# A change to a kernel

A Trainium2 kernel in raw Bass. Each change is traced through the code before it is run; then its result is given, and at the end why.

## The inputs

From the reference program:

~~~python
kernel_name = 'mk_flamingo_gated_d1_seqx_r8_a0ae12'
~~~

The reference program's inputs, by name, type and shape:

~~~text
x: float32 [16, 64, 256]
ctx_2048: float32 [16, 64, 256]
g_xattn: float32 [1]
g_ffn: float32 [1]
L0_xattn_Wq: float32 [64, 64]
L0_xattn_bq: float32 [64]
L0_xattn_Wk: float32 [64, 64]
L0_xattn_bk: float32 [64]
L0_xattn_Wv: float32 [64, 64]
L0_xattn_bv: float32 [64]
L0_xattn_Wo: float32 [64, 64]
L0_xattn_bo: float32 [64]
L0_ffn_w_gating: float32 [2, 256, 1024]
L0_ffn_w_linear: float32 [1024, 256]
~~~

## The kernel

This version passes the check below. Parts that the changes do not touch are left out, as marked.

~~~python
from contextlib import ExitStack
import numpy as np
import concourse.bass as bass
from concourse import mybir
ALU = mybir.AluOpType
ACT = mybir.ActivationFunctionType
AX = mybir.AxisListType
F32 = mybir.dt.float32
BF16 = mybir.dt.bfloat16
I32 = mybir.dt.int32
I16 = mybir.dt.int16
B, CH, T = 16, 64, 256
H, D = 8, 8
HID = 1024
P = 128
TILES = B // 2
UNITS = 2 * H
KC = T // P
EPS = 1e-5
SCORE_SCALE = 1.0 / float(np.sqrt(np.float32(D)))
Q_TERMS = (0, 0, 0, 1, 1, 2)
K_TERMS = (0, 1, 2, 0, 1, 0)
TERMS = len(Q_TERMS)
MAX_ROW = 64
F_CH = HID // P
DIRECT_AT, OUT_AT, TURN_AT, ROTATED_AT, V_AT = 3, 7, 10, 11, 14
PAIRS = F_CH // 2
ROWS = TILES * P
HALF = ROWS // 2
HEAD_ORDER = (0, 2, 4, 6, 1, 3, 5, 7)
E4M3_MAGIC = 1.5 * 2.0 ** 20
E4M3_MIN_NORMAL = 2.0 ** -6
F32_EXPONENT = 0x7F800000
BF16_EXPONENT = 0x7F80
TWO_BF16_ONES = 1.0 + 0x3F80 / 2.0 ** 23
E4M3_MAGIC_BF16 = 1.5 * 2.0 ** 4
def rope_tables():
    theta = (1.0 / np.float32(10000.0) ** (np.arange(0, D // 2, 2, dtype=np.float32) / np.float32(D // 2)))
    angle = np.arange(T, dtype=np.float32)[None, :] * theta.astype(np.float32)[:, None]
    cos, sin = np.ones((D, T), np.float32), np.zeros((D, T), np.float32)
    for d in range(D // 2):
        cos[d] = np.cos(angle[d % 2])
        sin[d] = np.sin(angle[d % 2]) * (-1.0 if d < 2 else 1.0)
    return np.tile(cos, (P // D, 1)), np.tile(sin, (P // D, 1))
def rope_partner():
    d = np.arange(CH) % D
    return np.arange(CH) - d + np.where(d < D // 2, (d + 2) % 4, d)
def flamingo_layer(nc, x, ctx, g_xattn, g_ffn, w_heads, b_heads, wo_bv, w_gating, w_linear, cos_sin, ident, ones, out):
# ... lines 49 to 51 left out
    parts_dram = nc.dram_tensor("parts_dram", (2, 2, P, TERMS, T), BF16, kind="Internal").ap()
    with ExitStack() as stack:
        def sb(name, shape, dt):
            return stack.enter_context(nc.sbuf_tensor(name, shape, dt))
        def sem(name):
            return stack.enter_context(nc.semaphore(name))
# ... lines 58 to 102 left out
        xn_t = sb("xn_t", [P, 2, KC, HALF], BF16)
# ... lines 104 to 106 left out
        w_gate8 = sb("w_gate8", [P, KC * HID], BF16)
        w_up8 = sb("w_up8", [P, KC * HID], BF16)
        w_down8 = sb("w_down8", [P, F_CH * T], BF16)
        gelu_b, up_b = [ctx_sb[:, n * ROWS:(n + 1) * ROWS].bitcast(BF16).rearrange("p (m r) -> p m r", m=2)
                        for n in range(2)]
        act_b = sb("act_b", [P, 2, 2 * HALF], BF16)
        act_pow = sb("act_pow", [P, 2, 2 * HALF], BF16)
        act_sum = sb("act_sum", [P, 2, 2 * HALF], BF16)
        act8 = (q_exp[0], k_exp[0])
        ffn_b = xn_sb[:, 0:TILES * T // 2].bitcast(BF16)
        def bank(name):
            return stack.enter_context(nc.psum_tensor(name, [P, 512], F32))
        exp_ps = [bank(f"exp_ps{n}") for n in range(2)]
        max_ps = [bank(f"max_ps{n}") for n in range(2)]
        pv_ps = [bank(f"pv_ps{n}") for n in range(2)]
        misc_a = bank("misc_a")
        misc_b = bank("misc_b")
        ffn_ps = (max_ps, exp_ps)
        turned_max = [bank[0:2 * UNITS, 0:P // 2].bitcast(BF16) for bank in (misc_b, misc_a)]
        down_banks = (*pv_ps, misc_a, misc_b)
        def pair(buffer, slot):
            return buffer[:, slot]
        def turned_rows(bank):
            return bank[:].bitcast(BF16).rearrange("p (c r) -> p c r", c=KC)
        x_early = sem("x_early")
        x_loaded = sem("x_loaded")
        w_loaded = sem("w_loaded")
        consts_loaded = sem("consts_loaded")
        g_loaded = sem("g_loaded")
        ones_loaded = sem("ones_loaded")
# ... lines 137 to 139 left out
        wts_ready = sem("wts_ready")
# ... lines 141 to 166 left out
        maxrow_ready = sem("maxrow_ready")
# ... lines 168 to 183 left out
        xt_ready = sem("xt_ready")
        up_done = sem("up_done")
        gelu_ready = sem("gelu_ready")
        act_ready = sem("act_ready")
        act8_ready = sem("act8_ready")
        last_act8_ready = sem("last_act8_ready")
        down_done = sem("down_done")
# ... lines 191 to 193 left out
        EARLY = 2
        W_DMAS = 5
        CONST_DMAS = 5
        PARTS_STORED = 6 * 16
        EXPANDED = 3 * 16
        NEWTON_STEPS = 3
        LN_STEPS = 6 + 4 * NEWTON_STEPS
        def wait(eng, s, count):
            if isinstance(count, int) and count <= 0:
                return
            eng.wait_ge(s, count)
        def cols(i, n):
            return bass.ds(i * n, n)
        def run_steps(eng, step):
            def one(k, known):
                step(k, known % 2, *(0 <= known + ahead < TILES for ahead in (3, 2, 1, 0, -1)))
            for k in range(-3, 1):
                one(k, k)
            with eng.Fori(1, TILES - 4, 2) as k:
                one(k, 1)
                one(k + 1, 2)
            for k in range(TILES - 3, TILES):
                one(k, k)
        def is_step(k, *steps):
            return isinstance(k, int) and k in steps
        def rsqrt_start(eng, s, count, moments, norm):
            value, half, y, _ = norm
            eng.tensor_scalar(value, moments, EPS, None, ALU.add).then_inc(s, 1)
            eng.tensor_scalar(half, moments, EPS, -0.5, ALU.add, ALU.mult).then_inc(s, 1)
            eng.wait_ge(s, count + 1)
            eng.tensor_scalar(y.bitcast(I32), value.bitcast(I32), 1, None, ALU.logical_shift_right).then_inc(s, 1)
            eng.wait_ge(s, count + 3)
            eng.tensor_scalar(y.bitcast(I32), y.bitcast(I32), -1.0, float(0x5F3759DF), ALU.mult, ALU.add).then_inc(s, 1)
        def rsqrt_newton(eng, s, count, norm):
            _, half, y, work = norm
            eng.wait_ge(s, count)
            if y.shape[1] == 1:
                eng.scalar_tensor_tensor(work, y, y, half, ALU.mult, ALU.mult).then_inc(s, 1)
                eng.wait_ge(s, count + 1)
            else:
                eng.tensor_tensor(work, y, y, ALU.mult).then_inc(s, 1)
                eng.wait_ge(s, count + 1)
                count += 1
                eng.tensor_tensor(work, work, half, ALU.mult).then_inc(s, 1)
                eng.wait_ge(s, count + 1)
            eng.scalar_tensor_tensor(y, work, 1.5, y, ALU.add, ALU.mult).then_inc(s, 1)
        def round_hidden(eng, m, ready):
            eng.wait_ge(act_ready, 4 * m + 4)
            at = m % PAIRS * 2 * HALF
            eng.tensor_tensor(act8[m // PAIRS][:, at:at + 2 * HALF], act_sum[:, m % 2], act_pow[:, m % 2],
                              ALU.subtract).then_inc(ready, 1)
        def store(eng, s, b):
            eng.dma_start(out_tiles[s][:, 2 * b:2 * b + 2, :], x_sb[64 * s:64 * s + 64, 2 * b * T:(2 * b + 2) * T]
                          .rearrange("c (i t) -> c i t", t=T)).then_inc(out_stored, 16)
        block = stack.enter_context(nc.Block())
        @block.sync
        def _(sp):
            def load_tiles(dst, src, first, last, loaded):
                for s in range(2):
                    sp.dma_start(dst[64 * s:64 * s + 64, first * T:last * T].rearrange("c (i t) -> c i t", t=T),
                                 src[s][:, first:last, :]).then_inc(loaded, 16)
# ... lines 255 to 263 left out
            def fetch_ctx(i, p):
                wait(sp, v_done, i - 1)
                for s in range(2):
                    src = ctx_tiles[s][:, bass.ds(i, 1), :].rearrange("c i t -> c (i t)")
                    sp.dma_start(ctx_v[p][64 * s:64 * s + 64, :], src).then_inc(ctx_v_loaded[p], 16)
            def max_trip(i, p, s):
                sp.wait_ge(maxrow_ready, 2 * i + s + 1)
                sp.dma_start(q_exp[p][MAX_ROW:MAX_ROW + 2, s * H * T:(s + 1) * H * T],
                             max_rows[:, s]).then_inc(max_loaded[s], 16)
            def send_out(i, p):
                part_sems = (part0_ready, part1_ready, part2_ready)
                for part, (first, count) in enumerate(((0, 3), (3, 2), (5, 1))):
                    sp.wait_ge(part_sems[part], i + 1)
                    src = parts[:, part:part + 1, 0:T].broadcast_to((P, count, T))
                    sp.dma_start(parts_dram[p, 0][:, first:first + count, :], src).then_inc(parts_stored, 16)
                for first, count in ((0, 3), (3, 2), (5, 1)):
                    sp.dma_start(parts_dram[p, 1][:, first:first + count, :],
                                 parts[:, 0:count, T:2 * T]).then_inc(parts_stored, 16)
# ... lines 282 to 292 left out
            def step(k, par, project, split, maxima, exps, finish):
                if maxima:
                    bring_in(k + 1, 1 - par, 1)
                if exps:
                    max_trip(k, par, 1)
                if split:
                    if is_step(k, -2):
                        sp.wait_ge(zeroed_v, 3)
                        sp.wait_ge(zeroed_p, 3)
                        for p in range(2):
                            sp.dma_start(k_exp[p][MAX_ROW:MAX_ROW + 2, :].bitcast(F32), ones).then_inc(ones_loaded, 16)
                    fetch_ctx(k + 2, par)
                    send_out(k + 2, par)
                    bring_in(k + 2, par, 0)
                if maxima:
                    max_trip(k + 1, 1 - par, 0)
# ... lines 309 to 315 left out
        def _(pool):
# ... lines 317 to 320 left out
            def load_weights(n):
                if n < 2:
                    src = w_gating[n].rearrange("(c p) f -> p c f", p=P)
                    stage = w_stage[n][:].rearrange("p (c f) -> p c f", c=KC)
                else:
                    src = w_linear.rearrange("(f p) t -> p f t", p=P)
                    stage = w_stage[n][:].rearrange("p (f t) -> p f t", t=T)
                pool.dma_start(stage, src).then_inc(wts_loaded[n], 16)
            def half_of(t, c):
                return t[:, c * HID:(c + 1) * HID]
            def add_weights(n, c):
                pool.wait_ge(wts_pow, 2 * n + 2)
                wait(pool, wts_ready, 2 * n)
                nc.gpsimd.tensor_tensor(half_of(w_sum, c), half_of(w_stage[n], c), half_of(w_pow[n], c),
                                        ALU.add).then_inc(wts_sum, 1)
            def round_weights(n, c):
                pool.wait_ge(wts_sum, 2 * n + c + 1)
                nc.gpsimd.tensor_tensor(half_of((w_gate8, w_up8, w_down8)[n], c), half_of(w_sum, c),
                                        half_of(w_pow[n], c), ALU.subtract).then_inc(wts_ready, 1)
            def split_parts(i):
                pool.wait_ge(qk_ready, i + 1)
# ... lines 342 to 349 left out
            def of_both(t):
                return t.rearrange("p (n t) -> p n t", n=2)
            table = [rope_sb[:, n:n + 1, :].broadcast_to((P, 2, T)) for n in range(2)]
            def rotate_by_cos(i):
                pool.wait_ge(rope_done, 4 * i + 2)
                wait(pool, qk_ready, i)
                nc.gpsimd.tensor_tensor(of_both(by_cos[:]), of_both(rope_a[:]), table[0],
                                        ALU.mult).then_inc(cos_done, 1)
            def rotate_by_sin(i):
                pool.wait_ge(rope_done, 4 * i + 4)
                nc.gpsimd.tensor_tensor(of_both(by_sin[:]), of_both(rope_b[:]), table[1],
                                        ALU.mult).then_inc(sin_done, 1)
                wait(pool, left_ready, i)
                wait(pool, part0_ready, i)
                pool.wait_ge(cos_done, i + 1)
                pool.wait_ge(sin_done, i + 1)
                nc.gpsimd.tensor_tensor(qk[:], by_cos[:], by_sin[:], ALU.add).then_inc(qk_ready, 1)
            norm2_ap = [n[:] for n in norm2]
            def second_newton(i):
                _, half, y, work = norm2_ap
                for n in range(NEWTON_STEPS):
                    base = LN_STEPS * i + 6 + 4 * n
                    pool.wait_ge(ln2, base)
                    nc.gpsimd.tensor_tensor(work, y, y, ALU.mult).then_inc(ln2, 1)
                    pool.wait_ge(ln2, base + 1)
                    nc.gpsimd.tensor_tensor(work, work, half, ALU.mult).then_inc(ln2, 1)
                    pool.wait_ge(ln2, base + 2)
                    nc.gpsimd.tensor_tensor(work, work, one_and_half[:], ALU.add).then_inc(ln2, 1)
                    pool.wait_ge(ln2, base + 3)
                    nc.gpsimd.tensor_tensor(y, work, y, ALU.mult).then_inc(ln2, 1)
            def residual(i):
                pool.wait_ge(y_ready, i + 1)
                nc.gpsimd.tensor_tensor(x_sb[:, cols(i, T)], x_sb[:, cols(i, T)], attn_y[:],
                                        ALU.add).then_inc(x1_ready, 1)
            def round_second(i):
                pool.wait_ge(xn2_ready, 3 * i + 3)
                wait(pool, xnb_ready, i)
                nc.gpsimd.tensor_tensor(xn2_sum[:], xn2[:], xn2_pow[:], ALU.add).then_inc(xn2_summed, 1)
                pool.wait_ge(xn2_summed, i + 1)
                nc.gpsimd.tensor_tensor(xn_b[:, cols(i, T)], xn2_sum[:], xn2_pow[:],
                                        ALU.subtract).then_inc(xnb_ready, 1)
# ... lines 391 to 394 left out
            def step(k, par, project, split, maxima, exps, finish):
                if is_step(k, TILES - 2):
                    round_weights(1, 0)
                    round_weights(1, 1)
                if is_step(k, TILES - 1):
                    add_weights(2, 0)
                    add_weights(2, 1)
                if split:
                    split_parts(k + 2)
                if is_step(k, TILES - 3):
                    add_weights(1, 0)
                if is_step(k, -1):
                    load_weights(2)
                    add_weights(0, 0)
                    add_weights(0, 1)
                if project:
                    rotate_by_cos(k + 3)
                if is_step(k, -1):
                    round_weights(0, 0)
                if finish:
                    residual(k - 1)
                    second_newton(k - 1)
                if project:
                    rotate_by_sin(k + 3)
                if is_step(k, -1):
                    round_weights(0, 1)
                if is_step(k, TILES - 3):
                    add_weights(1, 1)
                if is_step(k, TILES - 1):
                    round_weights(2, 0)
                if finish:
                    round_second(k - 1)
                if is_step(k, TILES - 1):
                    round_weights(2, 1)
            run_steps(pool, step)
            residual(TILES - 1)
            for m in range(2 * PAIRS - 1):
                round_hidden(pool, m, act8_ready)
                if m == 0:
                    round_second(TILES - 1)
        @block.scalar
        def _(act):
            act.wait_ge(zeroed_v, 1)
            w_blocks = w_proj[:].rearrange("c (n d) -> c n d", d=P)
            for s in range(2):
                act.dma_start(w_blocks[64 * s:64 * s + 64, :, 64 * s:64 * s + 64], w_heads).then_inc(w_loaded, 16)
            for s in range(2):
                act.dma_start(b_proj[64 * s:64 * s + 64, :], b_heads).then_inc(w_loaded, 16)
            act.dma_start(rope_sb[:], cos_sin).then_inc(w_loaded, 16)
            for n, g in enumerate((g_xattn, g_ffn)):
                act.dma_start(gates[:, n:n + 1], g.broadcast_to((P, 1))).then_inc(g_loaded, 16)
# ... lines 446 to 448 left out
            def take_bias():
                act.wait_ge(gates_ready, 1)
                act.wait_ge(bias_done, 1)
                nc.scalar.activation(out_bias[:], misc_b[:, 0:1], ACT.Identity, bias=b_proj[:, 4:5]).then_inc(
                    gates_ready, 1)
                act.wait_ge(gates_ready, 2)
                nc.scalar.activation(gated_bo[:], out_bias[:], ACT.Copy, scale=tanh_g[:, 0:1]).then_inc(
                    gates_ready, 1)
            def take_rope(i, direct):
                src, dst = (misc_b, rope_a) if direct else (misc_a, rope_b)
                act.wait_ge(proj_done, 4 * i + (2 if direct else 4))
                wait(act, cos_done if direct else sin_done, i)
                for n in range(2):
                    b = 2 * n + (0 if direct else 1)
                    nc.scalar.activation(dst[:, n * T:(n + 1) * T], src[:, n * T:(n + 1) * T], ACT.Identity,
                                         bias=b_proj[:, b:b + 1]).then_inc(rope_done, 1)
            def take_v(i, p):
                act.wait_ge(v_done, i + 1)
                wait(act, pv_done, 4 * (i - 1))
                dst = v_ext[p][:].rearrange("p (m b) r -> p m b r", b=2)
                src = misc_b[:, 0:2 * P].rearrange("p (m b d) -> p m b d", b=2, d=D)
                for hl in range(2):
                    nc.scalar.copy(dst[:, :, hl, hl * D:(hl + 1) * D], src[:, :, hl, :]).then_inc(v_ready, 1)
            def take_part0(i):
                act.wait_ge(qk_ready, i + 1)
                wait(act, parts_stored, PARTS_STORED * i)
                wait(act, part2_ready, i)
                nc.scalar.copy(parts[:, 0, :], qk[:]).then_inc(part0_ready, 1)
            def take_part1(i):
                act.wait_ge(left_ready, i + 1)
                nc.scalar.copy(parts[:, 1, :], left1[:]).then_inc(part1_ready, 1)
            def take_y(i):
                act.wait_ge(wo_done, i + 1)
                wait(act, x1_ready, i)
                if is_step(i, 0):
                    act.wait_ge(gates_ready, 3)
                nc.scalar.activation(attn_y[:], misc_a[:, 0:T], ACT.Identity, bias=gated_bo[:],
                                     scale=tanh_g[:, 0:1]).then_inc(y_ready, 1)
            def take_max(i, s):
                act.wait_ge(maxt_done, 2 * i + s + 1)
                wait(act, max_loaded[s], 16 * i)
                nc.scalar.copy(max_rows[:, s], turned_max[s]).then_inc(maxrow_ready, 1)
            def take_turned(n, bank, first, count):
                act.wait_ge(xt_done, n + 1)
                at = slice(first % 4 * P, (first % 4 + count) * P)
                nc.scalar.copy(xn_t[:, first // 4, :, at], turned_rows(bank)[:, :, at]).then_inc(xt_ready, 1)
            def step(k, par, project, split, maxima, exps, finish):
                for u in range(UNITS):
                    if exps:
                        act.wait_ge(scores_done, UNITS * k + u + 1)
                        wait(act, pv_done, 4 * k + u // 4 - 1)
                        nc.scalar.activation(probs[:, u % 8, :], exp_ps[u % 2][:], ACT.Exp,
                                             scale=SCORE_SCALE).then_inc(exp_done, 1)
                    if u == 0 and exps:
                        take_v(k, par)
                    if u == 2 and exps:
                        take_max(k, 1)
                    if u == 1 and split:
                        take_part0(k + 2)
                    if u == 4 and split:
                        take_part1(k + 2)
                    if u == 1 and is_step(k, 0):
                        take_bias()
                    if u == 7 and finish:
                        take_y(k - 1)
                    if u == 10 and maxima:
                        take_max(k + 1, 0)
                    if u == DIRECT_AT + 2 and project:
                        take_rope(k + 3, True)
                    if u == ROTATED_AT + 2 and project:
                        take_rope(k + 3, False)
                    if u == 4 and is_step(k, TILES - 1):
                        take_turned(0, misc_b, 0, 4)
            run_steps(act, step)
            def gelu(j, slot, chunk):
                act.wait_ge(up_done, j + 1)
                at = slice(chunk * HALF, (chunk + 1) * HALF)
                nc.scalar.activation(gelu_b[:, slot, at], ffn_ps[chunk][0][:], ACT.Gelu_apprx_tanh).then_inc(
                    gelu_ready, 1)
                nc.scalar.copy(up_b[:, slot, at], ffn_ps[chunk][1][:]).then_inc(gelu_ready, 1)
            def take_down(b):
                act.wait_ge(down_done, b + 1)
                nc.scalar.copy(ffn_b[:, cols(b, 2 * T)], down_banks[b][:]).then_inc(ffnb_ready, 1)
            for m in range(2 * PAIRS):
                wait(act, act_ready, 4 * (m - 2) + 1)
                for chunk in range(2):
                    gelu(2 * m + chunk, m % 2, chunk)
                    if m == 0 and chunk == 0:
                        take_y(TILES - 1)
                if m == 1:
                    take_turned(1, misc_b, TILES // 2, TILES // 2 - 1)
                if m == PAIRS - 1:
                    take_turned(2, misc_a, TILES - 1, 1)
                if m == PAIRS + 1:
                    take_down(0)
                    take_down(1)
            for b in (2, 3):
                take_down(b)
            for b in (2, 3):
                act.wait_ge(out_ready, b + 1)
                store(act, 1, b)
        @block.vector
        def _(dve):
            nc.vector.memset(w_proj[:], 0.0).then_inc(zeroed_v, 1)
            nc.vector.memset(w_out[:], 0.0).then_inc(zeroed_v, 1)
            def first_norm(first, count, base):
# ... lines 555 to 568 left out
                for i in tiles:
                    nc.vector.tensor_scalar(xn_sb[:, i * T:(i + 1) * T], x_sb[:, i * T:(i + 1) * T],
                                            moments[:, i, 0:1], norm1[2][:, i:i + 1], ALU.subtract,
                                            ALU.mult).then_inc(xn_ready, 1)
                return base
            dve.wait_ge(x_early, 32)
# ... lines 575 to 589 left out
            def max_high(i, s):
                dve.wait_ge(reduced, UNITS * i + H * (s + 1))
                wait(dve, maxt_done, 2 * (i - 1) + s + 1)
                nc.vector.tensor_scalar(max_parts[:, s, 0, :], max_cols[:, s, :], -1.0, None,
                                        ALU.mult).then_inc(maxpart_ready, 1)
            def max_low(i, s):
                dve.wait_ge(maxpart_ready, 4 * i + 2 * s + 1)
                nc.vector.scalar_tensor_tensor(max_parts[:, s, 1, :], max_cols[:, s, :], -1.0, max_parts[:, s, 0, :],
                                               ALU.mult, ALU.subtract).then_inc(maxpart_ready, 1)
            blocks = o_t[:].rearrange("p s t -> p (s t)").rearrange("p (n r) -> p n r", r=32)
            def divide(i, p, part):
                if part == 0:
                    dve.wait_ge(pv_done, 4 * (i + 1))
                    nc.vector.transpose(o_t[:].rearrange("p s t -> p (s t)"), pv_ps[p][:]).then_inc(ot_ready, 1)
                if part == 1:
                    dve.wait_ge(ot_ready, i + 1)
                    nc.vector.reciprocal(inv_sum[:], blocks[:, :, 16:18]).then_inc(inv_ready, 1)
                if part == 2:
                    dve.wait_ge(inv_ready, i + 1)
                    heads = blocks[:, :, 0:16].rearrange("p n (b d) -> p n b d", b=2)
                    inv = inv_sum[:].rearrange("p n (b o) -> p n b o", o=1).broadcast_to((P, 2 * T // 32, 2, D))
                    nc.vector.tensor_tensor(heads, heads, inv, ALU.mult).then_inc(scaled, 1)
                if part == 3:
                    dve.wait_ge(scaled, i + 1)
                    wait(dve, wo_done, i)
                    nc.vector.transpose(o_norm[:].rearrange("p s t -> p (s t)"),
                                        o_t[:].rearrange("p s t -> p (s t)")).then_inc(onorm_ready, 1)
            def second_stats(i):
                dve.wait_ge(x1_ready, i + 1)
                nc.vector.bn_stats(stats2[:], x_sb[:, cols(i, T)]).then_inc(ln2, 1)
            def second_moments(i):
                dve.wait_ge(ln2, LN_STEPS * i + 1)
                nc.vector.memset(norm2[3][:], 0.0)
                nc.vector.bn_aggr(moments2[:], stats2[:]).then_inc(ln2, 1)
            def second_guess(i):
                dve.wait_ge(ln2, LN_STEPS * i + 2)
                rsqrt_start(dve, ln2, LN_STEPS * i + 2, moments2[:, 1:2], [n[:] for n in norm2])
            def second_apply(i, steps=LN_STEPS):
                dve.wait_ge(ln2, LN_STEPS * i + steps)
                wait(dve, xnb_ready, i)
                nc.vector.tensor_scalar(xn2[:], x_sb[:, cols(i, T)], moments2[:, 0:1], norm2[2][:], ALU.subtract,
                                        ALU.mult).then_inc(xn2_ready, 1)
            def second_powers(i, part):
                dve.wait_ge(xn2_ready, 3 * i + 1 + part)
                if part == 0:
                    nc.vector.tensor_scalar(xn2_pow[:].bitcast(I32), xn2[:].bitcast(I32), F32_EXPONENT, None,
                                            ALU.bitwise_and).then_inc(xn2_ready, 1)
                else:
                    nc.vector.tensor_scalar(xn2_pow[:], xn2_pow[:], E4M3_MAGIC, E4M3_MAGIC * E4M3_MIN_NORMAL,
                                            ALU.mult, ALU.max).then_inc(xn2_ready, 1)
            def weight_powers(n):
                power = w_pow[n][:]
                dve.wait_ge(wts_loaded[n], 16)
                nc.vector.tensor_scalar(power.bitcast(I32), w_stage[n][:].bitcast(I32), F32_EXPONENT, None,
                                        ALU.bitwise_and).then_inc(wts_pow, 1)
                dve.wait_ge(wts_pow, 2 * n + 1)
                nc.vector.tensor_scalar(power, power, E4M3_MAGIC, E4M3_MAGIC * E4M3_MIN_NORMAL, ALU.mult,
                                        ALU.max).then_inc(wts_pow, 1)
            def step(k, par, project, split, maxima, exps, finish):
                for u in range(UNITS):
                    if maxima:
                        i = k + 1
                        s, h = u // H, u % H
                        dve.wait_ge(max_done, UNITS * i + u + 1)
                        if h == 0:
                            wait(dve, maxpart_ready, 4 * (i - 1) + 2 * s + 2)
                        nc.vector.tensor_reduce(max_cols[:, s, 2 * h:2 * h + 2],
                                                max_ps[u % 2][:].rearrange("p (c t) -> p c t", c=KC),
                                                AX.X, ALU.max).then_inc(reduced, 1)
                    if u == 0 and exps:
                        max_low(k, 1)
                    if u == 0 and is_step(k, TILES - 1):
                        weight_powers(2)
                    if u in (2, 3, 4, 5) and finish:
                        divide(k - 1, 1 - par, u - 2)
                    if u == 8 and maxima:
                        max_high(k + 1, 0)
                    if u == 9 and maxima:
                        max_low(k + 1, 0)
                    if u == 9 and finish:
                        second_stats(k - 1)
                    if u == 10 and finish:
                        second_moments(k - 1)
                    if u == 11 and finish:
                        second_guess(k - 1)
                    if u == 14 and finish:
                        second_apply(k - 1)
                    if u == 15 and finish:
                        second_powers(k - 1, 0)
                    if u == 15 and maxima:
                        max_high(k + 1, 1)
                    if u == 15 and finish:
                        second_powers(k - 1, 1)
                if is_step(k, -2):
                    weight_powers(0)
                    weight_powers(1)
            run_steps(dve, step)
            for part in range(4):
                divide(TILES - 1, 1, part)
            def hidden(m, slot):
                product, power = pair(act_b, slot), pair(act_pow, slot)
                dve.wait_ge(gelu_ready, 4 * m + 4)
                nc.vector.tensor_tensor(product, pair(gelu_b, slot), pair(up_b, slot), ALU.mult).then_inc(act_ready, 1)
                dve.wait_ge(act_ready, 4 * m + 1)
                wait(dve, act8_ready, m - 1)
                nc.vector.tensor_scalar(power.bitcast(I16), product.bitcast(I16), BF16_EXPONENT, None,
                                        ALU.bitwise_and).then_inc(act_ready, 1)
                dve.wait_ge(act_ready, 4 * m + 2)
                nc.vector.tensor_scalar(power, power, E4M3_MAGIC_BF16, E4M3_MAGIC_BF16 * E4M3_MIN_NORMAL, ALU.mult,
                                        ALU.max).then_inc(act_ready, 1)
                dve.wait_ge(act_ready, 4 * m + 3)
                nc.vector.tensor_tensor(pair(act_sum, slot), product, power, ALU.add).then_inc(act_ready, 1)
            def output(b):
                dve.wait_ge(ffnb_ready, b + 1)
                nc.vector.scalar_tensor_tensor(x_sb[:, cols(b, 2 * T)], ffn_b[:, cols(b, 2 * T)], tanh_g[:, 1:2],
                                               x_sb[:, cols(b, 2 * T)], ALU.mult, ALU.add).then_inc(out_ready, 1)
            for m in range(2 * PAIRS):
                hidden(m, m % 2)
                if m == 0:
                    last = TILES - 1
                    second_stats(last)
                    second_moments(last)
                    second_guess(last)
                    for n in range(NEWTON_STEPS):
                        rsqrt_newton(dve, ln2, LN_STEPS * last + 6 + 2 * n, [n[:] for n in norm2])
                    second_apply(last, 6 + 2 * NEWTON_STEPS)
                    second_powers(last, 0)
                    second_powers(last, 1)
                if m in (PAIRS + 1, PAIRS + 2):
                    output(m - PAIRS - 1)
            round_hidden(dve, 2 * PAIRS - 1, last_act8_ready)
            output(2)
            output(3)
        @block.tensor
        def _(pe):
            pe.wait_ge(w_loaded, 16 * W_DMAS)
            def project_bias():
                pe.wait_ge(consts_loaded, 16 * CONST_DMAS)
                pe.wait_ge(v_ready, 2)
                for s in range(2):
                    mm = nc.tensor.matmul(misc_b[64 * s:64 * s + 64, 0:1], w_o, bv_sb, start=True, stop=True)
                mm.then_inc(bias_done, 1)
            def project_part(i, direct, of_k):
                dst, n = (misc_b, 0) if direct else (misc_a, 1)
                if of_k:
                    pe.wait_ge(ctx_early if is_step(i, *range(EARLY)) else ctx_loaded, 32)
                    nc.tensor.matmul(dst[:, T:2 * T], w_proj[:, (2 + n) * P:(3 + n) * P], ctx_sb[:, cols(i, T)],
                                     start=True, stop=True).then_inc(proj_done, 1)
# ... lines 738 to 741 left out
            def project_v(i, p):
                pe.wait_ge(ctx_v_loaded[p], 16 * (i - p) + 32)
                for c in range(KC):
                    mm = nc.tensor.matmul(misc_b[:, c * P:(c + 1) * P], ctx_v[p][:, c * P:(c + 1) * P],
                                          w_proj[:, 4 * P:5 * P],
                                          start=True, stop=True)
                mm.then_inc(v_done, 1)
            def maximum_scores(i, p, u):
                wait(pe, reduced, UNITS * i + u - 1)
                for c in range(KC):
                    mm = nc.tensor.matmul(max_ps[u % 2][:, c * T:(c + 1) * T],
                                          q_exp[p][:, u * T + c * P:u * T + (c + 1) * P],
                                          k_exp[p][:, u * T:(u + 1) * T], start=True, stop=True)
                mm.then_inc(max_done, 1)
            def scores(i, p, u):
                wait(pe, exp_done, UNITS * i + u - 1)
                at = (u // H * H + HEAD_ORDER[u % H]) * T
                for c in range(KC):
                    mm = nc.tensor.matmul(exp_ps[u % 2][:, c * T:(c + 1) * T], k_exp[p][:, at + c * P:at + (c + 1) * P],
                                          q_exp[p][:, at:at + T], start=True, stop=True)
                mm.then_inc(scores_done, 1)
            def weigh(i, p, n):
                s, hl = n // 2, n % 2
                pe.wait_ge(exp_done, UNITS * i + 4 * n + 4)
                if n == 0:
                    pe.wait_ge(v_ready, 2 * (i + 1))
                    wait(pe, ot_ready, i - 1)
                for c in range(KC):
                    for g in range(4):
                        mm = nc.tensor.matmul(pv_ps[p][32 * g:32 * g + 32, s * T:(s + 1) * T],
                                              v_ext[p][:, (c * 2 + s) * H + 2 * g + hl, :],
                                              probs[:, (4 * n + g) % 8, c * T:(c + 1) * T],
                                              start=(hl == 0 and c == 0), stop=(hl == 1 and c == KC - 1))
                mm.then_inc(pv_done, 1)
            def turn_maxima(i, s):
                if is_step(i, 0) and s == 0:
                    pe.wait_ge(zeroed_v, 10)
                pe.wait_ge(maxpart_ready, 4 * i + 2 * s + 2)
                nc.tensor.transpose(turned_max[s], max_parts[:, s].rearrange("p j u -> p (j u)"),
                                    ident_b[:]).then_inc(maxt_done, 1)
            def out_projection(i):
                pe.wait_ge(onorm_ready, i + 1)
                for s in range(2):
                    mm = nc.tensor.matmul(misc_a[64 * s:64 * s + 64, 0:T], w_o, o_norm[:, s, :], start=True,
                                          stop=True)
                mm.then_inc(wo_done, 1)
            def turn_rows(bank, first, count):
                pe.wait_ge(xnb_ready, first + count)
                for c in range(KC):
                    for i in range(first, first + count):
                        mm = nc.tensor.transpose(turned_rows(bank)[:, c, i % 4 * P:(i % 4 + 1) * P],
                                                 xn_b[:, i * T + c * P:i * T + (c + 1) * P], ident_b[:])
                mm.then_inc(xt_done, 1)
            def step(k, par, project, split, maxima, exps, finish):
                def capped(i, by):
                    return by * (min(i, TILES - 1) + 1) if isinstance(i, int) else by * (i + 1)
                for u in range(UNITS):
                    if maxima:
                        if u == 0 and is_step(k, -1):
                            pe.wait_ge(ones_loaded, 32)
                        if u % H == 0:
                            pe.wait_ge(expanded[u // H], EXPANDED * (k + 2))
                        maximum_scores(k + 1, 1 - par, u)
                    if exps:
                        if u % H == 0:
                            pe.wait_ge(max_loaded[u // H], 16 * (k + 1))
                        scores(k, par, u)
                    if u == 1 and finish:
                        weigh(k - 1, 1 - par, 3)
                    if u == 2 and exps:
                        wait(pe, rope_done, capped(k + 2, 4))
                        wait(pe, y_ready, k - 1)
                        turn_maxima(k, 1)
                    if u == 1 and is_step(k, 0):
                        project_bias()
                    if u == DIRECT_AT and project:
                        if is_step(k, 0):
                            pe.wait_ge(gates_ready, 2)
                        wait(pe, rope_done, 4 * (k + 3))
                        wait(pe, v_ready, 2 * (k + 1))
                        project_part(k + 3, True, False)
                    if u == DIRECT_AT + 1 and project:
                        project_part(k + 3, True, True)
                    if u == OUT_AT and finish:
                        wait(pe, maxrow_ready, capped(k, 2))
                        out_projection(k - 1)
                    if u == TURN_AT and maxima:
                        if project:
                            pe.wait_ge(rope_done, 4 * (k + 3) + 2)
                        wait(pe, v_ready, 2 * (k + 1))
                        turn_maxima(k + 1, 0)
                    if u == ROTATED_AT and project:
                        wait(pe, rope_done, 4 * (k + 3))
                        wait(pe, maxrow_ready, 2 * (k + 1))
                        wait(pe, y_ready, k)
                        project_part(k + 3, False, False)
                    if u == ROTATED_AT + 1 and project:
                        project_part(k + 3, False, True)
                    if u == V_AT and maxima:
                        wait(pe, maxrow_ready, 2 * (k + 1) + 1)
                        project_v(k + 1, 1 - par)
                    if u == 3 and is_step(k, TILES - 1):
                        pe.wait_ge(v_ready, 2 * TILES)
                        turn_rows(misc_b, 0, 4)
                    if u in (5, 9, 13) and exps:
                        weigh(k, par, (u - 5) // 4)
            run_steps(pe, step)
            def gate_and_up(j, f, half, slot):
                wait(pe, gelu_ready, 2 * (j - 1))
                for w, dst in zip((w_gate8, w_up8), ffn_ps[slot]):
                    for c in range(KC):
                        mm = nc.tensor.matmul(dst[:], w[:, bass.ds(f * P + c * HID, P)], xn_t[:, half, c, :],
                                              start=(c == 0), stop=(c == KC - 1))
                mm.then_inc(up_done, 1)
            def down(at, bank):
                for f in range(F_CH):
                    mm = nc.tensor.matmul(bank[:, 0:T], act8[:, bass.ds(at + f * HALF, P)],
                                          w_down8[:, f * T:(f + 1) * T], start=(f == 0), stop=(f == F_CH - 1))
                mm.then_inc(down_done, 1)
            weigh(TILES - 1, 1, 3)
            def gate_and_up(j, f, half, slot):
                wait(pe, gelu_ready, 2 * (j - 1))
                for w, dst in zip((w_gate8, w_up8), ffn_ps[slot]):
                    for c in range(KC):
                        mm = nc.tensor.matmul(dst[:], w[:, bass.ds(f * P + c * HID, P)], xn_t[:, half, c, :],
                                              start=(c == 0), stop=(c == KC - 1))
                mm.then_inc(up_done, 1)
            def down(m):
                half, first = m // PAIRS, 2 * (m % PAIRS)
                if m < 2 * PAIRS - 1:
                    pe.wait_ge(act8_ready, m + 1)
                else:
                    pe.wait_ge(last_act8_ready, 1)
                for n in range(TILES // 2):
                    for f in (first, first + 1):
                        at = f * HALF + n * P
                        mm = nc.tensor.matmul(down_banks[half * 2 + n // 2][:, n % 2 * T:(n % 2 + 1) * T],
                                              act8[half][:, at:at + P],
                                              w_down8[:, f * T:(f + 1) * T], start=(f == 0 and n % 2 == 0),
                                              stop=(f == F_CH - 1 and n % 2 == 1))
                    if first + 2 == F_CH and n % 2 == 1:
                        mm.then_inc(down_done, 1)
            pe.wait_ge(wts_ready, 4)
            pe.wait_ge(xt_ready, 1)
            for m in range(2 * PAIRS):
                for n in range(2):
                    gate_and_up(2 * m + n, 2 * (m % PAIRS) + n, m // PAIRS, n)
                    if m == 0 and n == 0:
                        pe.wait_ge(maxrow_ready, 2 * TILES)
                        out_projection(TILES - 1)
                if m == 2:
                    pe.wait_ge(wts_ready, 6)
                    pe.wait_ge(ot_ready, TILES)
                if m == PAIRS - 1:
                    pe.wait_ge(y_ready, TILES)
                    turn_rows(misc_a, TILES - 1, 1)
                if m > 1:
                    down(m - 2)
                if m == 1:
                    turn_rows(misc_b, TILES // 2, TILES // 2 - 1)
                if m == PAIRS - 1:
                    pe.wait_ge(xt_ready, 3)
            down(2 * PAIRS - 2)
            down(2 * PAIRS - 1)
def kernel(x, ctx_2048, g_xattn, g_ffn, L0_xattn_Wq, L0_xattn_bq, L0_xattn_Wk, L0_xattn_bk, L0_xattn_Wv, L0_xattn_bv,
           L0_xattn_Wo, L0_xattn_bo, L0_ffn_w_gating, L0_ffn_w_linear):
    import concourse.bacc as bacc
    from concourse.bass_utils import run_bass_kernel_spmd
    partner = rope_partner()
    cos, sin = rope_tables()
    def column(b):
        return np.asarray(b).reshape(CH, 1)
    def turned(w):
        return np.asarray(w).T
# ... lines 916 to 928 left out
    args = [nc.dram_tensor(name, a.shape, mybir.dt.from_np(a.dtype), kind="ExternalInput").ap()
            for name, a in arrays.items()]
    out = nc.dram_tensor("out", (B, CH, T), F32, kind="ExternalOutput").ap()
# ... lines 932 to 934 left out
~~~

## The check

Each version is built for the chip and then run in the instruction-level simulator with its race detector on. The run must end, and the outputs must be finite and agree with the reference within bounds. A version can fail by a data race, a semaphore race, a deadlock, NaN or inf, wrong values, a read of memory that it has not written, or a refusal by the build. The simulator fills memory that was never written with NaN and refuses most reads of bytes that still belong to an earlier tile.

## Change 1, to the kernel above

~~~diff
--- before.py
+++ after.py
@@ -23,7 +23,11 @@
 TERMS = len(Q_TERMS)
 MAX_ROW = 64
 F_CH = HID // P
+EARLY_AT = (4, 7, 10, 13)
+OUT_LAST = 4
+HIDDEN_AT = 10
 DIRECT_AT, OUT_AT, TURN_AT, ROTATED_AT, V_AT = 3, 7, 10, 11, 14
+EARLY_CHUNKS = 4
 PAIRS = F_CH // 2
 ROWS = TILES * P
 HALF = ROWS // 2
@@ -121,7 +125,8 @@
         pv_ps = [bank(f"pv_ps{n}") for n in range(2)]
         misc_a = bank("misc_a")
         misc_b = bank("misc_b")
-        ffn_ps = (max_ps, exp_ps)
+        def ffn_ps(j):
+            return max_ps if j < EARLY_CHUNKS or j % 2 == 0 else exp_ps
         turned_max = [bank[0:2 * UNITS, 0:P // 2].bitcast(BF16) for bank in (misc_b, misc_a)]
         down_banks = (*pv_ps, misc_a, misc_b)
         def pair(buffer, slot):
@@ -427,10 +432,11 @@
                 if is_step(k, TILES - 1):
                     round_weights(2, 1)
             run_steps(pool, step)
-            residual(TILES - 1)
             for m in range(2 * PAIRS - 1):
                 round_hidden(pool, m, act8_ready)
-                if m == 0:
+                if m == 1:
+                    residual(TILES - 1)
+                if m == 2:
                     round_second(TILES - 1)
         @block.scalar
         def _(act):
@@ -492,6 +498,14 @@
                 act.wait_ge(xt_done, n + 1)
                 at = slice(first % 4 * P, (first % 4 + count) * P)
                 nc.scalar.copy(xn_t[:, first // 4, :, at], turned_rows(bank)[:, :, at]).then_inc(xt_ready, 1)
+            def gelu(j):
+                slot, at = j // 2 % 2, slice(j % 2 * HALF, (j % 2 + 1) * HALF)
+                if j % 2 == 0:
+                    wait(act, act_ready, 4 * (j // 2 - 2) + 1)
+                act.wait_ge(up_done, j + 1)
+                nc.scalar.activation(gelu_b[:, slot, at], ffn_ps(j)[0][:], ACT.Gelu_apprx_tanh).then_inc(
+                    gelu_ready, 1)
+                nc.scalar.copy(up_b[:, slot, at], ffn_ps(j)[1][:]).then_inc(gelu_ready, 1)
             def step(k, par, project, split, maxima, exps, finish):
                 for u in range(UNITS):
                     if exps:
@@ -517,25 +531,21 @@
                         take_rope(k + 3, True)
                     if u == ROTATED_AT + 2 and project:
                         take_rope(k + 3, False)
-                    if u == 4 and is_step(k, TILES - 1):
+                    if u - 1 in EARLY_AT and is_step(k, TILES - 1):
+                        gelu(EARLY_AT.index(u - 1))
+                    if u == 2 and is_step(k, TILES - 1):
                         take_turned(0, misc_b, 0, 4)
             run_steps(act, step)
-            def gelu(j, slot, chunk):
-                act.wait_ge(up_done, j + 1)
-                at = slice(chunk * HALF, (chunk + 1) * HALF)
-                nc.scalar.activation(gelu_b[:, slot, at], ffn_ps[chunk][0][:], ACT.Gelu_apprx_tanh).then_inc(
-                    gelu_ready, 1)
-                nc.scalar.copy(up_b[:, slot, at], ffn_ps[chunk][1][:]).then_inc(gelu_ready, 1)
             def take_down(b):
                 act.wait_ge(down_done, b + 1)
                 nc.scalar.copy(ffn_b[:, cols(b, 2 * T)], down_banks[b][:]).then_inc(ffnb_ready, 1)
             for m in range(2 * PAIRS):
-                wait(act, act_ready, 4 * (m - 2) + 1)
-                for chunk in range(2):
-                    gelu(2 * m + chunk, m % 2, chunk)
-                    if m == 0 and chunk == 0:
+                for j in (2 * m, 2 * m + 1):
+                    if j >= EARLY_CHUNKS:
+                        gelu(j)
+                    if j == OUT_LAST:
                         take_y(TILES - 1)
-                if m == 1:
+                if m == PAIRS - 2:
                     take_turned(1, misc_b, TILES // 2, TILES // 2 - 1)
                 if m == PAIRS - 1:
                     take_turned(2, misc_a, TILES - 1, 1)
@@ -645,6 +655,19 @@
                 dve.wait_ge(wts_pow, 2 * n + 1)
                 nc.vector.tensor_scalar(power, power, E4M3_MAGIC, E4M3_MAGIC * E4M3_MIN_NORMAL, ALU.mult,
                                         ALU.max).then_inc(wts_pow, 1)
+            def hidden(m, slot):
+                product, power = pair(act_b, slot), pair(act_pow, slot)
+                dve.wait_ge(gelu_ready, 4 * m + 4)
+                nc.vector.tensor_tensor(product, pair(gelu_b, slot), pair(up_b, slot), ALU.mult).then_inc(act_ready, 1)
+                dve.wait_ge(act_ready, 4 * m + 1)
+                wait(dve, act8_ready, m - 1)
+                nc.vector.tensor_scalar(power.bitcast(I16), product.bitcast(I16), BF16_EXPONENT, None,
+                                        ALU.bitwise_and).then_inc(act_ready, 1)
+                dve.wait_ge(act_ready, 4 * m + 2)
+                nc.vector.tensor_scalar(power, power, E4M3_MAGIC_BF16, E4M3_MAGIC_BF16 * E4M3_MIN_NORMAL, ALU.mult,
+                                        ALU.max).then_inc(act_ready, 1)
+                dve.wait_ge(act_ready, 4 * m + 3)
+                nc.vector.tensor_tensor(pair(act_sum, slot), product, power, ALU.add).then_inc(act_ready, 1)
             def step(k, par, project, split, maxima, exps, finish):
                 for u in range(UNITS):
                     if maxima:
@@ -680,32 +703,24 @@
                         max_high(k + 1, 1)
                     if u == 15 and finish:
                         second_powers(k - 1, 1)
+                    if u == HIDDEN_AT and is_step(k, TILES - 1):
+                        hidden(0, 0)
+                if is_step(k, TILES - 1):
+                    hidden(1, 1)
                 if is_step(k, -2):
                     weight_powers(0)
                     weight_powers(1)
             run_steps(dve, step)
             for part in range(4):
                 divide(TILES - 1, 1, part)
-            def hidden(m, slot):
-                product, power = pair(act_b, slot), pair(act_pow, slot)
-                dve.wait_ge(gelu_ready, 4 * m + 4)
-                nc.vector.tensor_tensor(product, pair(gelu_b, slot), pair(up_b, slot), ALU.mult).then_inc(act_ready, 1)
-                dve.wait_ge(act_ready, 4 * m + 1)
-                wait(dve, act8_ready, m - 1)
-                nc.vector.tensor_scalar(power.bitcast(I16), product.bitcast(I16), BF16_EXPONENT, None,
-                                        ALU.bitwise_and).then_inc(act_ready, 1)
-                dve.wait_ge(act_ready, 4 * m + 2)
-                nc.vector.tensor_scalar(power, power, E4M3_MAGIC_BF16, E4M3_MAGIC_BF16 * E4M3_MIN_NORMAL, ALU.mult,
-                                        ALU.max).then_inc(act_ready, 1)
-                dve.wait_ge(act_ready, 4 * m + 3)
-                nc.vector.tensor_tensor(pair(act_sum, slot), product, power, ALU.add).then_inc(act_ready, 1)
             def output(b):
                 dve.wait_ge(ffnb_ready, b + 1)
                 nc.vector.scalar_tensor_tensor(x_sb[:, cols(b, 2 * T)], ffn_b[:, cols(b, 2 * T)], tanh_g[:, 1:2],
                                                x_sb[:, cols(b, 2 * T)], ALU.mult, ALU.add).then_inc(out_ready, 1)
             for m in range(2 * PAIRS):
-                hidden(m, m % 2)
-                if m == 0:
+                if m > 1:
+                    hidden(m, m % 2)
+                if m == 2:
                     last = TILES - 1
                     second_stats(last)
                     second_moments(last)
@@ -792,6 +807,17 @@
                         mm = nc.tensor.transpose(turned_rows(bank)[:, c, i % 4 * P:(i % 4 + 1) * P],
                                                  xn_b[:, i * T + c * P:i * T + (c + 1) * P], ident_b[:])
                 mm.then_inc(xt_done, 1)
+            def gate_and_up(j):
+                half, f = j // F_CH, j % F_CH
+                if j < EARLY_CHUNKS + 1:
+                    wait(pe, gelu_ready, 2 * j)
+                elif j > EARLY_CHUNKS + 1:
+                    pe.wait_ge(gelu_ready, 2 * (j - 1))
+                for w, dst in zip((w_gate8, w_up8), ffn_ps(j)):
+                    for c in range(KC):
+                        mm = nc.tensor.matmul(dst[:], w[:, c * HID + f * P:c * HID + (f + 1) * P], xn_t[:, half, c, :],
+                                              start=(c == 0), stop=(c == KC - 1))
+                mm.then_inc(up_done, 1)
             def step(k, par, project, split, maxima, exps, finish):
                 def capped(i, by):
                     return by * (min(i, TILES - 1) + 1) if isinstance(i, int) else by * (i + 1)
@@ -840,32 +866,18 @@
                     if u == V_AT and maxima:
                         wait(pe, maxrow_ready, 2 * (k + 1) + 1)
                         project_v(k + 1, 1 - par)
-                    if u == 3 and is_step(k, TILES - 1):
+                    if u == 1 and is_step(k, TILES - 1):
                         pe.wait_ge(v_ready, 2 * TILES)
                         turn_rows(misc_b, 0, 4)
+                    if u in EARLY_AT and is_step(k, TILES - 1):
+                        if u == EARLY_AT[0]:
+                            pe.wait_ge(wts_ready, 4)
+                            pe.wait_ge(xt_ready, 1)
+                        gate_and_up(EARLY_AT.index(u))
                     if u in (5, 9, 13) and exps:
                         weigh(k, par, (u - 5) // 4)
             run_steps(pe, step)
-            def gate_and_up(j, f, half, slot):
-                wait(pe, gelu_ready, 2 * (j - 1))
-                for w, dst in zip((w_gate8, w_up8), ffn_ps[slot]):
-                    for c in range(KC):
-                        mm = nc.tensor.matmul(dst[:], w[:, bass.ds(f * P + c * HID, P)], xn_t[:, half, c, :],
-                                              start=(c == 0), stop=(c == KC - 1))
-                mm.then_inc(up_done, 1)
-            def down(at, bank):
-                for f in range(F_CH):
-                    mm = nc.tensor.matmul(bank[:, 0:T], act8[:, bass.ds(at + f * HALF, P)],
-                                          w_down8[:, f * T:(f + 1) * T], start=(f == 0), stop=(f == F_CH - 1))
-                mm.then_inc(down_done, 1)
             weigh(TILES - 1, 1, 3)
-            def gate_and_up(j, f, half, slot):
-                wait(pe, gelu_ready, 2 * (j - 1))
-                for w, dst in zip((w_gate8, w_up8), ffn_ps[slot]):
-                    for c in range(KC):
-                        mm = nc.tensor.matmul(dst[:], w[:, bass.ds(f * P + c * HID, P)], xn_t[:, half, c, :],
-                                              start=(c == 0), stop=(c == KC - 1))
-                mm.then_inc(up_done, 1)
             def down(m):
                 half, first = m // PAIRS, 2 * (m % PAIRS)
                 if m < 2 * PAIRS - 1:
@@ -881,13 +893,12 @@
                                               stop=(f == F_CH - 1 and n % 2 == 1))
                     if first + 2 == F_CH and n % 2 == 1:
                         mm.then_inc(down_done, 1)
-            pe.wait_ge(wts_ready, 4)
-            pe.wait_ge(xt_ready, 1)
+            pe.wait_ge(maxrow_ready, 2 * TILES)
             for m in range(2 * PAIRS):
-                for n in range(2):
-                    gate_and_up(2 * m + n, 2 * (m % PAIRS) + n, m // PAIRS, n)
-                    if m == 0 and n == 0:
-                        pe.wait_ge(maxrow_ready, 2 * TILES)
+                for j in (2 * m, 2 * m + 1):
+                    if j >= EARLY_CHUNKS:
+                        gate_and_up(j)
+                    if j == OUT_LAST:
                         out_projection(TILES - 1)
                 if m == 2:
                     pe.wait_ge(wts_ready, 6)
@@ -897,7 +908,7 @@
                     turn_rows(misc_a, TILES - 1, 1)
                 if m > 1:
                     down(m - 2)
-                if m == 1:
+                if m == PAIRS - 2:
                     turn_rows(misc_b, TILES // 2, TILES // 2 - 1)
                 if m == PAIRS - 1:
                     pe.wait_ge(xt_ready, 3)
~~~

### Trace

1. Hunks in order.
- Constants EARLY_AT=(4,7,10,13), OUT_LAST=4, HIDDEN_AT=10, EARLY_CHUNKS=4.
- `ffn_ps` becomes a function: chunks j<4 and even j use max_ps, odd j≥5 use exp_ps.
- Pool: residual(7) moves behind round_hidden(1), and round_second(7) behind round_hidden(2).
- ACT: `gelu(j)` moves up. Chunks 0..3 run in step 7 at u=5,8,11,14. take_turned(0) goes from u=4 to u=2, take_y(7) follows gelu(4), and take_turned(1) moves to m=2.
- DVE: hidden(0,0) at u=10 of step 7, hidden(1,1) after that step, the tile-7 norm after hidden(2).
- PE: `gate_and_up(j)` moves up with new waits. turn_rows(misc_b,0,4) goes to u=1, chunks 0..3 to u=4,7,10,13, out_projection(7) after chunk 4, and turn_rows(misc_b,4,3) to m=2. Duplicate definitions go. The waits on wts_ready 4 and xt_ready 1 move to u=4.

2. Names. TILES=8, F_CH=8, PAIRS=4, UNITS=16. Step 7 is in the unrolled tail, so k is an int and `is_step` works. j=0..15 gives half=j//8 and f=j%8, the same indices as 2*(m%4)+n before. The gelu slot j//2%2 equals m%2. The removed `down(at, bank)` was shadowed already.

3. Does turn_rows(misc_b,0,4) at u=1 overwrite live data? The last misc_b users are turn_maxima(7,0), read by take_max(7,0), and project_v(7), read by take_v(7). project_v waits maxrow_ready 15, and turn_rows waits `v_ready, 2 * TILES`=16. take_v(7) runs on ACT at u=0 and needs v_done 8 and pv_done 24, both from step 6 or earlier, so the wait is met. It also needs xnb_ready 4, from round_second(3) in Pool step 4. misc_a, not misc_b, holds turned_max[1] at u=2.

4. take_turned(0) at ACT u=2 needs xt_done 1. PE issues it at u=1, after scores u=1 and weigh(6,3), so ACT can reach it. take_max(7,1), earlier in the same ACT u=2, needs PE turn_maxima at u=2. That waits y_ready 6 (take_y(5), step 6) and maxpart_ready 32 (DVE u=0). No circle.

5. Chunk 0 writes max_ps[0] and max_ps[1] at PE u=4 with `wait(pe, gelu_ready, 0)`, which is skipped. Might DVE still be reducing tile 7? turn_maxima(7,1), at PE u=2, waits `maxpart_ready, 4 * i + 2 * s + 2`=32. The increment to 32 is max_low(7,1), which waits 31 from max_high(7,1), which waited `reduced`=16*7+16=128. Every reduction is complete before u=4, and no maximum_scores runs in step 7.

6. Operands of chunk 0: wts_ready 4 comes from the Pool rounds at the start of step 6; xt_ready 1 covers xn_t half 0. Both waits precede the first matmul.

7. Hand run of the early chunks:
- PE u=4 gives up_done 1; ACT u=5 gelu(0) gives gelu_ready 2.
- PE u=7 chunk 1 waits 2; ACT u=8 gives 4.
- PE u=10 chunk 2 waits 4; ACT u=11 gives 6.
- PE u=13 chunk 3 waits 6; ACT u=14 gives 8.

Each PE wait needs ACT at u=5, 8 or 11, whose exps need scores up to that same u, issued earlier on PE. ACT's pv_done waits are 28 at u=4..7 (weigh(6,3), u=1), 29 at u=8 (PE u=5) and 30 at u=12 (PE u=9). No cycle. With one bank pair, each chunk waits for both reads of the preceding one, so no bank is written while read.

8. At PE u=7, out_projection(6) comes before chunk 1. It needs onorm_ready 7, from DVE divide at u=2..5, ahead of hidden(0). maxrow_ready 16 came at ACT u=2. Met.

9. Do gelu_b and up_b overwrite ctx_sb too soon? Its last read is project_part(7,False,True) in step 4, whose proj_done take_rope awaited on ACT. w_stage[2] is loaded at step -1, while ctx_sb is still live. The placement of w_pow[2], xn_b and w_sum is left out and no guess is made.

10. hidden(0) at DVE u=10 waits gelu_ready 4, from ACT u=8. ACT up to u=8 needs from DVE only onorm_ready 7 (through PE) and the maxima, both earlier in DVE order. take_y(6) needs x1_ready 6, from step 6. Later DVE work for tile 6 is merely delayed. hidden(1) waits 8, from ACT u=14, which needs nothing from DVE after hidden(0). divide(7) follows, and weigh(7,0) asks only ot_ready 6.

11. Slots afterwards. gelu(4) waits act_ready 1, so hidden(0) has read slot 0. gelu(6) waits act_ready 5, so hidden(1) has read slot 1. hidden(2) waits act8_ready 1 before rewriting act_pow slot 0, and its act_sum write follows; hidden(3) waits 2. These are the Pool's reads.

12. Chunk 4 waits gelu_ready 8: max_ps is free. Chunk 5 falls between the two branches and waits for nothing. Is exp_ps free? weigh(7,1,3) waited `exp_done`=16*7+16=128, so all exps are complete and this closes. Chunk 6 waits 10 (gelu(4), max_ps), chunk 7 waits 12 (gelu(5), exp_ps), chunk 8 waits 14 (gelu(6)), chunk 15 waits 28 (gelu(13)). Each matches the last reader of its bank pair.

13. out_projection(7) writes misc_a. take_y(6) read it at ACT u=7, before the gelu(3) that PE awaited through 8; the Trainium skill's PSUM page states that the ScalarE queue is strict FIFO. o_norm needs onorm_ready 8 from divide(7), ahead of hidden(2).

14. Tail cycle test. ACT gelu(4), then take_y(7) needs wo_done 8. Pool round_hidden(0) and (1) need act_ready 4 and 8, then residual(7) needs y_ready 8. DVE hidden(2) needs gelu_ready 12, hence chunk 5, issued after out_projection(7). Then second_stats(7) needs x1_ready 8. Pool round_hidden(2) needs act_ready 12, and round_second(7) needs xn2_ready 24, produced after hidden(2) without PE. All progress.

15. PE m=2: wts_ready 6 and ot_ready 8, down(0) on act8_ready 1, then turn_rows(misc_b,4,3) on xnb_ready 7, which comes from Pool step 7. ACT take_turned(1) at m=2 waits xt_done 2. PE m=3: chunks 6 and 7, turn_rows(misc_a,7,1) on y_ready 8 and xnb_ready 8, down(1), xt_ready 3. ACT m=3 gelu(6) and gelu(7) come before take_turned(2), with the same order on PE. Half 1 starts at chunk 8 after xt_ready 3. misc_a and misc_b become down banks only from down(4).

16. act8[0]=q_exp[0]: its last readers, scores(6), precede chunk 0 on PE, and round_hidden(0) stands behind up_done through gelu_ready and act_ready. k_exp[0] comes later still. Tile 7 uses parity 1, so its live scores are untouched.

17. Weighing: no printed line breaks. The riskiest new access is the chunk-0 write to max_ps at step 7, closed by the maxpart_ready 32 wait of turn_maxima(7,1); second is chunk 5 without a wait, closed by exp_done 128. What remains is an unseen alias with ctx_sb in step 7. The forecast is a pass.

Verdict before the run: it passes the check (chance of passing: 84 in 100).

### Result

The version passed the check.

## Why change 1 passed

A near version deadlocked:

~~~text
DeadlockException: Deadlock detected!
simulate(): machine quiescent with 26 timeline(s) still parked — deadlock:
  core 0 I-1334: parked on SemWait { wait: SyncWait { sync_type: semaphore, id: 150, ant_name: Some("wo_done"), wait_mode: sem_ge_imm, wait_value: Some(8), wait_reg: None }, receive_overhead_ns: 4 }
  core 0 I-2097: parked on SemWait { wait: SyncWait { sync_type: semaphore, id: 145, ant_name: Some("pv_done"), wait_mode: sem_ge_imm, wait_value: Some(32), wait_reg: None }, receive_overhead_ns: 7 }
[cut]
~~~

From that version to this one:

~~~diff
--- before.py
+++ after.py
@@ -878,4 +878,5 @@
                         weigh(k, par, (u - 5) // 4)
             run_steps(pe, step)
+            weigh(TILES - 1, 1, 3)
             def down(m):
                 half, first = m // PAIRS, 2 * (m % PAIRS)
~~~

The place most easily broken is PE's hand-over from the last attention step to the tail. The change deletes definitions on both sides of `weigh(TILES - 1, 1, 3)` and keeps that call. From the code, it is the only source of the fourth `pv_done` increment of tile 7: step 7 issues n = 0, 1, 2 (29, 30, 31), and the kept call makes 32.

`divide(7)` on DVE starts with `dve.wait_ge(pv_done, 4 * (i + 1))`, which is 32. Its last part raises `onorm_ready` to 8, `out_projection(7)` waits for that and raises `wo_done` to 8, and `take_y(7)` waits for that.

The near version lacks only this call. Its message shows both ends of the chain parked: I-2097 on `pv_done` 32, likely `divide(7)`, and I-1334 on `wo_done` 8, likely `take_y(7)`. PE is likely parked between them on `onorm_ready` 8; the list is cut.

The call has a second duty: its wait for `exp_done` 128 is what frees exp_ps for chunk 5, which falls between the two branches of the new `gate_and_up`. The early chunks are safe because `turn_maxima(7,1)` waits `maxpart_ready` 32 before chunk 0, and chunks 1 to 4 wait `gelu_ready` 2, 4, 6, 8.

On a chip. No chip run of this version is shown, and a pass in the simulator leaves that open.

The trace in hindsight. Steps 5, 7 and 12 decided it: max_ps is free at chunk 0, chunks 1 to 4 follow their readers, and chunk 5 relies on `exp_done` 128. Step 14 left out the link the near run breaks, `pv_done` 32 into `divide(7)`; step 13 only took `onorm_ready` 8 from there. Step 10 is false twice. "needs from DVE only onorm_ready 7 (through PE) and the maxima": ACT u=8 also waits `pv_done` 29, from `weigh(7,0)`, which waits `ot_ready` 6 from DVE, made earlier by `divide(5)`. "weigh(7,0) asks only ot_ready 6": it also waits `exp_done` 116 and `v_ready` 16. Neither changes the outcome. Step 9 rested on left-out allocations; the pass settles that doubt for the simulator only.

To carry over. When part of a loop's tail moves into its last step and duplicate definitions around it go, check that the call finishing the last tile stays: count its final increment against the waits on it, and list which unguarded bank writes lean on its waits.
